# A change to a kernel

A Trainium2 kernel in Tile for eight cores. Each change is traced through the code before it is run; then its result is given, and at the end why.

## The reference

~~~python
import numpy as np
import jax
import jax.numpy as jnp
def _softmax(x, axis=-1):
    return jax.nn.softmax(x, axis=axis)
def _gelu(x):
    return jax.nn.gelu(x, approximate=True)
def _silu(x):
    return jax.nn.silu(x)
def _sigmoid(x):
    return jax.nn.sigmoid(x)
def _layernorm(x, axis=-1, eps=1e-5):
    m = jnp.mean(x, axis=axis, keepdims=True)
    v = jnp.var(x, axis=axis, keepdims=True)
    return (x - m) / jnp.sqrt(v + eps)
def _scatter_add(tgt, idx, src, axis=0):
    return tgt.at[idx].add(src)
def _segment_sum(src, seg, n):
    return jax.ops.segment_sum(src, seg, n)
kernel_name = 'mk_adj_resnorm_d2_adj_512_022de6'
def setup_float32(seed: int = 0):
    np.random.seed(seed)
    _w = jnp.asarray
    def _rec_inputs():
        import jax
        import jax.numpy as jnp
        _gk = jax.random.key(0)
        x = -0.0002928 + 1 * jax.random.normal(jax.random.fold_in(_gk, 1), (32, 512, 512), jnp.float32)
        _w = (1.0 + jnp.arange(512, dtype=jnp.float32)) ** -0.5
        _w = _w / _w.mean()
        _pij = jnp.clip(0.03125 * _w[:, None] * _w[None, :], 0.0, 1.0)
        _a = jax.random.uniform(jax.random.fold_in(_gk, 2), (512, 512)) < _pij
        _a = jnp.logical_or(_a, jnp.eye(512, dtype=bool))
        _af = _a.astype(jnp.float32)
        adj = _af
        return x, adj
    x, adj = _rec_inputs()
    def _L0_gnn_setup():
        import jax, jax.numpy as jnp
        import numpy as np
        B, N, D = (4, 2048, 512)
        H, HD = (8, 64)
        key = jax.random.key(0)
        ks = jax.random.split(key, 6)
        x = jax.random.normal(ks[0], (B, N, D), dtype=jnp.float32)
        adj = (jax.random.uniform(ks[1], (N, N)) < 0.1).astype(jnp.float32)
        adj = jnp.maximum(adj, jnp.eye(N, dtype=jnp.float32))
        s = 0.02
        Wq = jax.random.normal(ks[2], (D, H * HD), dtype=jnp.float32) * s
        Wk = jax.random.normal(ks[3], (D, H * HD), dtype=jnp.float32) * s
        Wv = jax.random.normal(ks[4], (D, H * HD), dtype=jnp.float32) * s
        bq = jnp.zeros((H * HD,), dtype=jnp.float32)
        bk = jnp.zeros((H * HD,), dtype=jnp.float32)
        bv = jnp.zeros((H * HD,), dtype=jnp.float32)
        return {'x': x, 'adj': adj, 'Wq': Wq, 'bq': bq, 'Wk': Wk, 'bk': bk, 'Wv': Wv, 'bv': bv}
    _L0_gnn_all = _L0_gnn_setup()
    _L0_gnn_in = {k: v for k, v in _L0_gnn_all.items() if k in ('Wq', 'bq', 'Wk', 'bk', 'Wv', 'bv', )}
    del _L0_gnn_all
    def _L1_gnn_setup():
        import jax, jax.numpy as jnp
        import numpy as np
        B, N, F_IN, F_OUT = (16, 2048, 512, 512)
        key = jax.random.key(0)
        k1, k2, k3 = jax.random.split(key, 3)
        x = jax.random.normal(k1, (B, N, F_IN), dtype=jnp.float32)
        adj = jax.random.uniform(k2, (N, N), dtype=jnp.float32)
        bound = np.sqrt(6.0 / F_OUT)
        weight = jax.random.uniform(k3, (F_IN, F_OUT), dtype=jnp.float32, minval=-bound, maxval=bound)
        bias = jnp.zeros((F_OUT,), dtype=jnp.float32)
        return {'x': x, 'adj': adj, 'weight': weight, 'bias': bias}
    _L1_gnn_all = _L1_gnn_setup()
    _L1_gnn_in = {k: v for k, v in _L1_gnn_all.items() if k in ('weight', 'bias', )}
    del _L1_gnn_all
    return {
        "x": x,
        "adj": adj,
        "L0_gnn_Wq": _L0_gnn_in["Wq"],
        "L0_gnn_bq": _L0_gnn_in["bq"],
        "L0_gnn_Wk": _L0_gnn_in["Wk"],
        "L0_gnn_bk": _L0_gnn_in["bk"],
        "L0_gnn_Wv": _L0_gnn_in["Wv"],
        "L0_gnn_bv": _L0_gnn_in["bv"],
        "L1_gnn_weight": _L1_gnn_in["weight"],
        "L1_gnn_bias": _L1_gnn_in["bias"],
    }
def reference_float32(x, adj, L0_gnn_Wq, L0_gnn_bq, L0_gnn_Wk, L0_gnn_bk, L0_gnn_Wv, L0_gnn_bv, L1_gnn_weight, L1_gnn_bias):
    import jax
    import jax.numpy as jnp
    def _L0_gnn_ref(x, adj, Wq, bq, Wk, bk, Wv, bv):
        import jax, jax.numpy as jnp
        import numpy as np
        B, N, D = (4, 2048, 512)
        H, HD = (8, 64)
        b, n, _ = x.shape
        q = (x @ Wq + bq).reshape(b, n, H, HD)
        k = (x @ Wk + bk).reshape(b, n, H, HD)
        v = (x @ Wv + bv).reshape(b, n, H, HD)
        scores = jnp.einsum('bihd,bjhd->bhij', q, k) / jnp.sqrt(jnp.float32(HD))
        mask = jnp.where(adj == 0, jnp.float32(-1000000000.0), jnp.float32(0.0))
        scores = scores + mask[None, None, :, :]
        weights = jax.nn.softmax(scores, axis=-1)
        out = jnp.einsum('bhij,bjhd->bihd', weights, v)
        return out.reshape(b, n, H * HD)
    def _L1_gnn_ref(x, adj, weight, bias):
        import jax, jax.numpy as jnp
        import numpy as np
        B, N, F_IN, F_OUT = (16, 2048, 512, 512)
        deg = adj.sum(axis=1)
        deg_inv_sqrt = jnp.where(deg > 0, jax.lax.rsqrt(deg), 0.0)
        norm_adj = adj * deg_inv_sqrt[:, None] * deg_inv_sqrt[None, :]
        support = jnp.einsum('bni,io->bno', x, weight)
        output = jnp.einsum('nm,bmo->bno', norm_adj, support)
        return output + bias
    x = _layernorm(x + _L0_gnn_ref(x, adj, L0_gnn_Wq, L0_gnn_bq, L0_gnn_Wk, L0_gnn_bk, L0_gnn_Wv, L0_gnn_bv), axis=-1)
    x = _layernorm(x + _L1_gnn_ref(x, adj, L1_gnn_weight, L1_gnn_bias), axis=-1)
    return x
def setup_inputs():
    return {k: jnp.asarray(v).astype(jnp.bfloat16) for k, v in setup_float32(0).items()}
def reference(**inputs):
    out = reference_float32(**{k: v.astype(jnp.float32) for k, v in inputs.items()})
    return jax.tree.map(lambda v: v.astype(jnp.bfloat16), out)
~~~

## The kernel

This version passes the check below.

~~~python
import concourse.bass as bass
import concourse.tile as tile
from concourse import mybir
from concourse.libnrt import get_dma_mask_from_physical, logical_to_physical_core_id, PhysicalAddress
from concourse.kernels.custom_comms.mesh import tile_mesh_allgather_device
from concourse.masks import make_identity
BF = mybir.dt.bfloat16
F32 = mybir.dt.float32
ALU = mybir.AluOpType
ACTF = mybir.ActivationFunctionType
ET = mybir.EngineType
NB = 4
NT = 4
NC = 4
H = 8
HD = 64
POOL_MASKS = (0, 2, 4, 10, 13)
POOL_MASKS_LAST = (0, 2, 4, 9, 11, 13)
RZ_LO, RZ_HI = 1e-15, 1e12
def input_shard_spec():
    return {"x": (("core_a", "core_b", "hbm"), None, None)}
def rank0_route(arm):
    lead = arm.logical - arm.logical % 8
    phys = logical_to_physical_core_id(lead, arm.node_id_4)
    pa = PhysicalAddress.from_phys(phys, node_id=arm.node_id_4)
    return phys, pa
def kernel(tc, ins, outs):
    nc = tc.nc
    out = outs[0]
    x, adj = ins["x"], ins["adj"]
    groups = [list(range(8))]
    from contextlib import ExitStack
    with ExitStack() as st:
        const = st.enter_context(tc.sbuf_pool(name="const", bufs=1))
        io = st.enter_context(tc.sbuf_pool(name="io", bufs=2))
        work = st.enter_context(tc.sbuf_pool(name="work", bufs=2))
        pp = st.enter_context(tc.sbuf_pool(name="pp", bufs=6))
        fbp = st.enter_context(tc.sbuf_pool(name="fbp", bufs=2))
        small = st.enter_context(tc.sbuf_pool(name="small", bufs=8))
        ps_s = st.enter_context(tc.psum_pool(name="ps_s", bufs=2))
        ps_o = st.enter_context(tc.psum_pool(name="ps_o", bufs=2))
        ps_p = st.enter_context(tc.psum_pool(name="ps_p", bufs=2))
        dram = st.enter_context(tc.tile_pool(name="dram", bufs=1, space=bass.MemoryType.DRAM))
        xs = [const.tile([128, NT, 512], BF, name=f"x{b}") for b in range(NB)]
        def xr(b):
            return x[b].rearrange("(p t) c -> p t c", t=NT)
        wt = {n: const.tile([128, NC, 512], BF, name=n) for n in
              ("L0_gnn_Wq", "L0_gnn_Wk", "L0_gnn_Wv", "L1_gnn_weight")}
        def load_w(name, eng):
            eng.dma_start(out=wt[name][:], in_=ins[name].rearrange("(k p) o -> p k o", p=128))
        adj_sb = const.tile([128, NT, 512], BF, name="adj_sb")
        bqk = const.tile([128, 2, NC], BF, name="bqk")
        bqk_f = const.tile([128, 2, NC], F32, name="bqk_f")
        bv_b = const.tile([128, 512], BF, name="bv_b")
        bg_b = const.tile([128, 512], BF, name="bg_b")
        ident = const.tile([128, 128], BF, name="ident")
        warm = const.tile([128, 512], BF, name="warm")
        mhalf = const.tile([128, NT], F32, name="mhalf")
        maskT = const.tile([128, NT, 512], BF, name="maskT")
        anT = const.tile([128, NT, 512], BF, name="anT")
        deg = const.tile([128, NT], F32, name="deg")
        dinv = const.tile([128, NT], F32, name="dinv")
        dpos = const.tile([128, NT], F32, name="dpos")
        diag = const.tile([128, NT, 128], BF, name="diag")
        rz_all = const.tile([128, NB, 4, 2, 4], F32, name="rz_all")
        actw = const.tile([128, 1], F32, name="actw")
        eps = const.tile([128, 1], F32, name="eps")
        vs = []
        for i in range(2):
            v = const.tile([128, NT, H, HD + 1], BF, name=f"v{i}")
            vs.append(v)
        okc = const.tile([128, 128], F32, name="okc")
        flag = const.tile([128, 2], F32, name="flag")
        flag_all = const.tile([128, 8, 2], F32, name="flag_all")
        cnt = const.tile([128, 1], F32, name="cnt")
        flag_sum = const.tile([128, 1], F32, name="flag_sum")
        ones = const.tile([128, 1], F32, name="ones")
        bad_i = const.tile([1, 1], mybir.dt.int32, name="bad_i")
        recv = [dram.tile([8, 128, NT * 512], BF, name=f"recv{b}") for b in range(2)]
        chunks = [(2, 0, 2), (2, 2, 4)] + [(3, t, t + 1) for t in range(NT)]
        recv_l = [const.tile([128, 7, (hi - lo) * 512], BF, name=f"recv_l{b}_{lo}") for b, lo, hi in chunks]
        fb_in = dram.tile([128, NB * NT * 512], BF, name="fb_in")
        fb_out = dram.tile([8, 128, NB * NT * 512], BF, name="fb_out")
        man = tc.manual_schedule(engines={ET.PE, ET.Activation, ET.DVE, ET.Pool, ET.SP})
        man.__enter__()
        nc.vector.memset(warm[:], 0.0)
        nc.vector.memset(mhalf[:], -0.5)
        nc.vector.memset(actw[:], 1.0)
        nc.vector.memset(eps[:], 1e-5)
        nc.vector.memset(ones[:], 1.0)
        nc.sync.dma_start(out=xs[0][:, 0:2, :], in_=xr(0)[:, 0:2, :])
        nc.scalar.dma_start(out=xs[0][:, 2:4, :], in_=xr(0)[:, 2:4, :])
        def load_w_cols(name, eng, lo, hi):
            eng.dma_start(out=wt[name][:, :, lo:hi], in_=ins[name].rearrange("(k p) o -> p k o", p=128)[:, :, lo:hi])
        load_w_cols("L0_gnn_Wq", nc.sync, 0, 256)
        load_w_cols("L0_gnn_Wk", nc.scalar, 0, 256)
        nc.sync.dma_start(out=bqk[:, 0, :], in_=ins["L0_gnn_bq"].rearrange("(k p) -> p k", p=128))
        nc.scalar.dma_start(out=bqk[:, 1, :], in_=ins["L0_gnn_bk"].rearrange("(k p) -> p k", p=128))
        make_identity(nc, ident[:])
        nc.scalar.preload_act_table_set("natural_log_exp_and_others")
        nc.sync.dma_start(out=adj_sb[:], in_=adj.rearrange("(p t) m -> p t m", t=NT))
        load_w("L0_gnn_Wv", nc.sync)
        load_w_cols("L0_gnn_Wq", nc.sync, 256, 512)
        load_w_cols("L0_gnn_Wk", nc.sync, 256, 512)
        nc.sync.dma_start(out=bv_b[:], in_=ins["L0_gnn_bv"][:].partition_broadcast(128))
        for i in range(2):
            nc.gpsimd.memset(vs[i][:, :, :, HD:HD + 1], 1.0)
        nc.sync.dma_start(out=xs[1][:], in_=xr(1))
        nc.sync.dma_start(out=bg_b[:], in_=ins["L1_gnn_bias"][:].partition_broadcast(128))
        load_w("L1_gnn_weight", nc.sync)
        nc.sync.dma_start(out=xs[2][:], in_=xr(2))
        nc.sync.dma_start(out=xs[3][:], in_=xr(3))
        pw = ps_p.tile([128, 512], F32, name="pw", tag="p")
        for i in range(6):
            nc.tensor.matmul(pw[:], warm[:, 0:128], warm[:], start=True, stop=True)
        S = [dict() for _ in range(NB)]
        def adj_deg(t):
            nc.vector.tensor_reduce(out=deg[:, t:t + 1], in_=adj_sb[:, t, :], axis=mybir.AxisListType.X, op=ALU.add)
        def adj_stats():
            nc.vector.tensor_scalar(out=dpos[:], in0=deg[:], scalar1=0.0, scalar2=None, op0=ALU.is_gt)
            nc.vector.tensor_scalar(out=dinv[:], in0=deg[:], scalar1=1e-30, scalar2=None, op0=ALU.max)
            nc.gpsimd.tensor_tensor(out=dinv[:], in0=dinv[:], in1=mhalf[:], op=ALU.pow)
            nc.vector.tensor_tensor(out=dinv[:], in0=dinv[:], in1=dpos[:], op=ALU.mult)
            for t in range(NT):
                nc.gpsimd.tensor_scalar(out=diag[:, t, :], in0=ident[:], scalar1=dinv[:, t:t + 1], scalar2=None, op0=ALU.mult)
        def adj_src(t, m):
            return adj_sb[:, t, :].rearrange("p (q m) -> p m q", m=NT)[:, m, :]
        def mask_unit(m):
            pt = ps_p.tile([128, 512], BF, name="ptT", tag="p")
            for t in range(NT):
                nc.tensor.transpose(pt[:, t * 128:(t + 1) * 128], adj_src(t, m), ident[:])
            nc.vector.tensor_scalar(out=maskT[:, m, :], in0=pt[:], scalar1=0.0, scalar2=None, op0=ALU.not_equal)
        def an_unit(m):
            pt = ps_p.tile([128, 512], F32, name="ptA", tag="p")
            for t in range(NT):
                nc.tensor.matmul(pt[:, t * 128:(t + 1) * 128], adj_src(t, m), diag[:, t, :], start=True, stop=True)
            nc.vector.tensor_scalar(out=anT[:, m, :], in0=pt[:], scalar1=dinv[:, m:m + 1], scalar2=None, op0=ALU.mult)
        def xT_unit(b, c2):
            d = S[b]
            if c2 == 0:
                d["xT"] = work.tile([128, NC, 512], BF, name="xT")
            pt = ps_p.tile([128, 2, 512], BF, name="ptx", tag="p")
            for t in range(NT):
                for c in range(2):
                    nc.tensor.transpose(pt[:, c, t * 128:(t + 1) * 128], xs[b][:, t, (2 * c2 + c) * 128:(2 * c2 + c + 1) * 128], ident[:])
            if b == 0 and c2 == 0:
                nc.scalar.copy(d["xT"][:, 0:2, :], pt[:])
            else:
                nc.vector.tensor_copy(d["xT"][:, 2 * c2:2 * c2 + 2, :], pt[:])
        def xT_dma(b):
            xT = S[b]["xT"] = work.tile([128, NC, 512], BF, name="xT")
            for t in range(NT):
                nc.sync.dma_start_transpose(out=xT[:, :, t * 128:(t + 1) * 128], in_=xr(b)[:, t, :])
        def qk_unit(b, which, m):
            d = S[b]
            w = wt["L0_gnn_Wq" if which == 0 else "L0_gnn_Wk"]
            if which == 0 and m == 0:
                d["qT"] = work.tile([128, NC, 512], BF, name="qT")
                d["kT"] = work.tile([128, NC, 512], BF, name="kT")
            dst = d["qT" if which == 0 else "kT"]
            pt = ps_p.tile([128, 512], F32, name="ptq", tag="p")
            for c in range(NC):
                nc.tensor.matmul(pt[:], w[:, c, m * 128:(m + 1) * 128], d["xT"][:, c, :], start=(c == 0), stop=(c == NC - 1))
            nc.scalar.activation(dst[:, m, :], pt[:], ACTF.Identity, bias=bqk_f[:, which, m:m + 1])
        def v_unit(b, t):
            d = S[b]
            d["v"] = vs[b % 2]
            pt = ps_p.tile([128, 512], F32, name="ptv", tag="p")
            for c in range(NC):
                nc.tensor.matmul(pt[:], d["xT"][:, c, t * 128:(t + 1) * 128], wt["L0_gnn_Wv"][:, c, :], start=(c == 0), stop=(c == NC - 1))
            nc.vector.tensor_tensor(out=d["v"][:, t, :, 0:HD], in0=pt[:].rearrange("p (h e) -> p h e", h=H),
                                    in1=bv_b[:].rearrange("p (h e) -> p h e", h=H), op=ALU.add)
        def row_stats(mv, src):
            stats = small.tile([128, 6], F32, name="stats")
            nc.vector.bn_stats(out=stats[:], in_=src)
            nc.vector.bn_aggr(out=mv, in_=stats[:])
        def rstd(mv, lo, hi):
            n = hi - lo
            lv = small.tile([128, NT], F32, name="lv")
            rs = small.tile([128, NT], F32, name="rs")
            nc.scalar.activation(lv[:, 0:n], mv[:, lo:hi, 1], ACTF.Ln, bias=eps[:])
            nc.scalar.activation(rs[:, 0:n], lv[:, 0:n], ACTF.Exp, scale=-0.5)
            return rs
        def emit_s(k):
            b, r = divmod(k, 16)
            pair, j = divmod(r, NT)
            d = S[b]
            s = d[("s", r)] = ps_s.tile([128, 2, 512], F32, name="s")
            for hh in range(2):
                lo = hh * 64
                nc.tensor.matmul(s[:, hh, :], d["kT"][lo:lo + 64, pair, j * 128:(j + 1) * 128],
                                 d["qT"][lo:lo + 64, pair, :], start=True, stop=True)
        def emit_exp(k):
            b, r = divmod(k, 16)
            p = S[b][("p", r)] = pp.tile([128, 2, 512], BF, name="p")
            nc.scalar.activation(p[:], S[b].pop(("s", r))[:], ACTF.Exp, scale=0.125)
        def emit_mask(k):
            b, r = divmod(k, 16)
            j = r % NT
            p = S[b][("p", r)]
            eng = nc.gpsimd if r in (POOL_MASKS if b + 1 < NB else POOL_MASKS_LAST) else nc.vector
            eng.tensor_tensor(out=p[:], in0=p[:], in1=maskT[:, j:j + 1, :].to_broadcast([128, 2, 512]), op=ALU.mult)
        def emit_av(k):
            b, r = divmod(k, 16)
            pair, j = divmod(r, NT)
            d = S[b]
            p = d.pop(("p", r))
            if j == 0:
                d["o"] = [ps_o.tile([128, 2, 2, HD + 1], F32, name="o") for _ in range(2)]
            for half in range(2):
                for ib in range(2):
                    i = half * 2 + ib
                    for hh in range(2):
                        nc.tensor.matmul(d["o"][half][:, ib, hh, :], p[:, hh, i * 128:(i + 1) * 128],
                                         d["v"][:, j, 2 * pair + hh, :],
                                         start=(j == 0 and ib == 0 and hh == 0), stop=(j == NT - 1 and ib == 1 and hh == 1))
        def norm(b, pair, half):
            d = S[b]
            if pair == 0 and half == 0:
                d["r"] = work.tile([128, NT, 512], BF, name="r")
                d["st1"] = small.tile([128, NT, 4, 6], F32, name="st1", bufs=2)
            o = d["o"][half]
            rz = rz_all[:, b, pair, half, :].rearrange("p (i h o) -> p i h o", i=2, h=2)
            nc.vector.reciprocal(rz, o[:, :, :, HD:HD + 1])
            dst = d["r"][:, 2 * half:2 * half + 2, pair * 128:(pair + 1) * 128].rearrange("p i (h e) -> p i h e", h=2)
            nc.vector.tensor_tensor(out=dst, in0=o[:, :, :, 0:HD], in1=rz.to_broadcast([128, 2, 2, HD]), op=ALU.mult)
        def ln1_add(b, pair, eng, lo=0, hi=NT):
            r = S[b]["r"][:, lo:hi, pair * 128:(pair + 1) * 128]
            eng.tensor_tensor(out=r, in0=r, in1=xs[b][:, lo:hi, pair * 128:(pair + 1) * 128], op=ALU.add)
        def ln1_stats(b, pair, lo=0, hi=NT):
            d = S[b]
            for t in range(lo, hi):
                nc.vector.bn_stats(out=d["st1"][:, t, pair, :], in_=d["r"][:, t, pair * 128:(pair + 1) * 128])
        def ln1_aggr(b, lo, hi):
            d = S[b]
            if lo == 0:
                d["x1"] = work.tile([128, NT, 512], BF, name="x1", bufs=1)
                d["x1b"] = work.tile([128, NT, 512], BF, name="x1b")
                d["mv1"] = small.tile([128, NT, 2], F32, name="mv1")
            for t in range(lo, hi):
                nc.vector.bn_aggr(out=d["mv1"][:, t, :], in_=d["st1"][:, t, :, :])
            d[("rs1", lo)] = rstd(d["mv1"], lo, hi)
        def ln1_norm(b, lo, hi):
            d = S[b]
            off = lo if ("rs1", lo) in d else 0
            rs = d[("rs1", off)]
            for t in range(lo, hi):
                nc.vector.tensor_scalar(out=d["x1"][:, t, :], in0=d["r"][:, t, :], scalar1=d["mv1"][:, t, 0:1],
                                        scalar2=rs[:, t - off:t - off + 1], op0=ALU.subtract, op1=ALU.mult)
                nc.gpsimd.tensor_tensor(out=d["x1b"][:, t, :], in0=d["x1"][:, t, :], in1=bg_b[:], op=ALU.add)
        def g1(b, k):
            d = S[b]
            if k == 0:
                d["uT"] = work.tile([128, NC, 512], BF, name="uT", bufs=1)
            pt = ps_p.tile([128, 512], F32, name="ptu", tag="p")
            for m in range(NT):
                nc.tensor.matmul(pt[:], d["x1"][:, m, k * 128:(k + 1) * 128], anT[:, m, :], start=(m == 0), stop=(m == NT - 1))
            nc.scalar.copy(d["uT"][:, k, :], pt[:])
        def g2_mm(b, t):
            d = S[b]
            if t == 0:
                d["y"] = io.tile([128, NT, 512], BF, name="yout")
                d["yt"] = work.tile([128, NT, 512], BF, name="yt", bufs=1)
                d["mv2"] = small.tile([128, NT, 2], F32, name="mv2")
            pt = d[("g2", t)] = ps_p.tile([128, 512], F32, name="pty", tag="p")
            for k in range(NC):
                nc.tensor.matmul(pt[:], d["uT"][:, k, t * 128:(t + 1) * 128], wt["L1_gnn_weight"][:, k, :], start=(k == 0), stop=(k == NC - 1))
        def g2_evac(b, t):
            d = S[b]
            y = d["yt"][:, t, :]
            nc.vector.tensor_tensor(out=y, in0=d.pop(("g2", t))[:], in1=d["x1b"][:, t, :], op=ALU.add)
            row_stats(d["mv2"][:, t, :], y)
        def g2_res(b, t):
            d = S[b]
            pt = d[("g2", t)] = ps_p.tile([128, 512], F32, name="pty", tag="p")
            nc.tensor.matmul(pt[:], ident[:], d["x1b"][:, t, :], start=True, stop=False)
            for k in range(NC):
                nc.tensor.matmul(pt[:], d["uT"][:, k, t * 128:(t + 1) * 128], wt["L1_gnn_weight"][:, k, :], start=False, stop=(k == NC - 1))
        def g2_res_stats(b, t):
            d = S[b]
            row_stats(d["mv2"][:, t, :], d[("g2", t)][:])
        def g2_res_norm(b, t):
            d = S[b]
            mv = d["mv2"]
            rs = rstd(mv, t, t + 1)
            nm = small.tile([128, 2], F32, name="nm2")
            nc.scalar.activation(nm[:, 0:1], mv[:, t, 0:1], ACTF.Identity, scale=-1.0)
            nc.scalar.activation(nm[:, 1:2], nm[:, 0:1], ACTF.Identity, scale=rs[:, 0:1])
            nc.scalar.activation(d["y"][:, t, :], d.pop(("g2", t))[:], ACTF.Identity, scale=rs[:, 0:1], bias=nm[:, 1:2])
        def g2(b, t):
            g2_mm(b, t)
            g2_evac(b, t)
        def ln2_rstd(b, lo, hi):
            d = S[b]
            rs = rstd(d["mv2"], lo, hi)
            nm = small.tile([128, NT], F32, name="nm")
            nc.vector.scalar_tensor_tensor(out=nm[:, 0:hi - lo], in0=d["mv2"][:, lo:hi, 0], scalar=-1.0, in1=rs[:, 0:hi - lo],
                                           op0=ALU.mult, op1=ALU.mult)
            d[("rs2", lo)] = (rs, nm)
        def ln2_norm(b, lo, hi, eng=None):
            d = S[b]
            rs, nm = d.pop(("rs2", lo))
            for t in range(lo, hi):
                if eng is None:
                    nc.scalar.activation(d["y"][:, t, :], d["yt"][:, t, :], ACTF.Identity, scale=rs[:, t - lo:t - lo + 1],
                                         bias=nm[:, t - lo:t - lo + 1])
                else:
                    eng.tensor_scalar(out=d["y"][:, t, :], in0=d["yt"][:, t, :], scalar1=d["mv2"][:, t, 0:1],
                                      scalar2=rs[:, t - lo:t - lo + 1], op0=ALU.subtract, op1=ALU.mult)
        def all_inc(arm, phys0):
            return sum(get_dma_mask_from_physical(logical_to_physical_core_id(arm.logical + r, arm.node_id_4), phys0).bit_count()
                       for r in range(1, 8))
        def send(b):
            yf = S[b]["y"][:].rearrange("p t c -> p (t c)")
            for arm in tc.SwitchCoreId([ET.Pool], n=256):
                rank = arm.logical % 8
                phys0, pa0 = rank0_route(arm)
                if rank == 0:
                    if b == 0:
                        cc.wait_entry_barrier(synchronizes=[])
                    cc.wait_inc(cc.sems[b], all_inc(arm, phys0), acquire=[recv[b][:]])
                else:
                    cc.remote_dma(recv[b][rank], yf, remote_sem=cc.sems[b], pid=pa0.pnc, routing_id=pa0.rid,
                                  dma_engine_mask=get_dma_mask_from_physical(int(arm) % 128, phys0))
            for arm in tc.SwitchCoreId([ET.SP], n=256):
                if arm.logical % 8 == 0:
                    nc.sync.dma_start(out=out[b].rearrange("(p t) c -> p (t c)", t=NT), in_=yf)
                    for r in range(1, 8):
                        nc.sync.dma_start(out=out[r * NB + b].rearrange("(p t) c -> p (t c)", t=NT), in_=recv[b][r])
        def send_chunk(b, lo, hi):
            c = chunks.index((b, lo, hi))
            sem = cc.sems[2 + c]
            y = S[b]["y"][:, lo:hi, :].rearrange("p t c -> p (t c)")
            for arm in tc.SwitchCoreId([ET.Pool], n=256):
                rank = arm.logical % 8
                phys0, pa0 = rank0_route(arm)
                if rank == 0:
                    if c == 2:
                        cc.wait_inc(sem, all_inc(arm, phys0) + 16, acquire=[recv_l[c][:], flag_all[:]])
                    else:
                        cc.wait_inc(sem, all_inc(arm, phys0), acquire=[recv_l[c][:]])
                else:
                    cc.remote_dma(recv_l[c][:, rank - 1, :], y, remote_sem=sem, pid=pa0.pnc, routing_id=pa0.rid,
                                  dma_engine_mask=get_dma_mask_from_physical(int(arm) % 128, phys0))
            dst = out.rearrange("(r b) (p t) c -> p r b (t c)", b=NB, t=NT)[:, :, b, lo * 512:hi * 512]
            for arm in tc.SwitchCoreId([ET.SP], n=256):
                if arm.logical % 8 == 0:
                    nc.sync.dma_start(out=dst[:, 0, :], in_=y)
                    nc.sync.dma_start(out=dst[:, 1:8, :], in_=recv_l[c][:])
        def flag_send():
            rz = rz_all[:].rearrange("p b q h x -> p (b q h x)")
            nc.vector.tensor_scalar(out=okc[:], in0=rz, scalar1=RZ_LO, scalar2=RZ_HI, op0=ALU.max, op1=ALU.min)
            nc.vector.tensor_tensor(out=okc[:], in0=okc[:], in1=rz, op=ALU.is_equal)
            nc.vector.tensor_reduce(out=cnt[:], in_=okc[:], axis=mybir.AxisListType.X, op=ALU.add)
            nc.vector.tensor_scalar(out=flag[:], in0=cnt[:].to_broadcast([128, 2]), scalar1=127.5, scalar2=None, op0=ALU.is_lt)
            cc.remote_dma_broadcast_einops(flag_all[:], flag[:], remote_sem=cc.sems[4], repeat="R p f -> S p R f")
        def flag_recv():
            for arm in tc.SwitchCoreId([ET.Pool], n=256):
                if arm.logical % 8 != 0:
                    cc.wait_inc(cc.sems[4], 16, acquire=[flag_all[:]])
            nc.vector.tensor_reduce(out=flag_sum[:], in_=flag_all[:, :, 0], axis=mybir.AxisListType.X, op=ALU.add)
            pt = ps_p.tile([128, 512], F32, name="ptf", tag="p")
            nc.tensor.matmul(pt[0:1, 0:1], flag_sum[:], ones[:], start=True, stop=True)
            nc.vector.tensor_copy(bad_i[:], pt[0:1, 0:1])
        def fallback():
            addm = const.tile([128, NT, 512], F32, name="addm")
            for t in range(NT):
                for m in range(NT):
                    nc.vector.tensor_scalar(out=addm[:, t, m * 128:(m + 1) * 128], in0=adj_src(t, m), scalar1=0.0, scalar2=-1e9,
                                            op0=ALU.is_equal, op1=ALU.mult)
            for b in range(NB):
                d = S[b]
                d.clear()
                for c2 in range(2):
                    xT_unit(b, c2)
                for m in range(NC):
                    qk_unit(b, 0, m)
                    qk_unit(b, 1, m)
                for t in range(NT):
                    v_unit(b, t)
                d["r"] = work.tile([128, NT, 512], BF, name="r")
                d["st1"] = small.tile([128, NT, 4, 6], F32, name="st1", bufs=2)
                for pair in range(4):
                    for t in range(NT):
                        s = ps_s.tile([128, 2, 512], F32, name="s")
                        sm = fbp.tile([128, 2, 512], F32, name="sm")
                        p = pp.tile([128, 2, 512], BF, name="p")
                        mx = small.tile([128, 2], F32, name="mx")
                        for hh in range(2):
                            lo = hh * 64
                            nc.tensor.matmul(s[:, hh, :], d["qT"][lo:lo + 64, pair, t * 128:(t + 1) * 128],
                                             d["kT"][lo:lo + 64, pair, :], start=True, stop=True)
                            nc.vector.scalar_tensor_tensor(out=sm[:, hh, :], in0=s[:, hh, :], scalar=0.125, in1=addm[:, t, :],
                                                           op0=ALU.mult, op1=ALU.add)
                        nc.vector.tensor_reduce(out=mx[:], in_=sm[:], axis=mybir.AxisListType.X, op=ALU.max)
                        nc.vector.tensor_tensor(out=sm[:], in0=sm[:], in1=mx[:].rearrange("p (h o) -> p h o", o=1).to_broadcast([128, 2, 512]),
                                                op=ALU.subtract)
                        nc.scalar.activation(p[:], sm[:], ACTF.Exp)
                        pT = pp.tile([128, 2, 512], BF, name="p")
                        pt = ps_p.tile([128, 2, 512], BF, name="ptx", tag="p")
                        for hh in range(2):
                            for j in range(NT):
                                nc.tensor.transpose(pt[:, hh, j * 128:(j + 1) * 128], p[:, hh, j * 128:(j + 1) * 128], ident[:])
                        nc.vector.tensor_copy(pT[:], pt[:])
                        o = ps_o.tile([128, 2, HD + 1], F32, name="of", tag="o")
                        for hh in range(2):
                            for j in range(NT):
                                nc.tensor.matmul(o[:, hh, :], pT[:, hh, j * 128:(j + 1) * 128], d["v"][:, j, 2 * pair + hh, :],
                                                 start=(j == 0 and hh == 0), stop=(j == NT - 1 and hh == 1))
                        rz = small.tile([128, 2, 1], F32, name="rz")
                        nc.vector.reciprocal(rz[:], o[:, :, HD:HD + 1])
                        nc.vector.tensor_tensor(out=d["r"][:, t, pair * 128:(pair + 1) * 128].rearrange("p (h e) -> p h e", h=2),
                                                in0=o[:, :, 0:HD], in1=rz[:].to_broadcast([128, 2, HD]), op=ALU.mult)
                for pair in range(4):
                    ln1_add(b, pair, nc.vector)
                    ln1_stats(b, pair)
                ln1_aggr(b, 0, NT)
                ln1_norm(b, 0, NT)
                for k in range(NC):
                    g1(b, k)
                for t in range(NT):
                    g2(b, t)
                ln2_rstd(b, 0, NT)
                ln2_norm(b, 0, NT)
                nc.sync.dma_start(out=fb_in[:, b * NT * 512:(b + 1) * NT * 512], in_=d["y"][:].rearrange("p t c -> p (t c)"))
            tile_mesh_allgather_device(tc, fb_out[:], fb_in[:], replica_groups=groups)
            for r in range(8):
                nc.sync.dma_start(out=out[r * NB:(r + 1) * NB].rearrange("b (p t) c -> p b (t c)", t=NT),
                                  in_=fb_out[r].rearrange("p (b f) -> p b f", b=NB))
        LAG = 3
        NS = 16 * NB
        from functools import partial as P
        ext = {}
        def at(slot, f):
            ext.setdefault(slot, []).append(f)
        units = {k: [] for k in range(NS + LAG)}
        def put(b, r, *us):
            units[16 * b + r].extend(us)
        d = S[0]
        d["xT"] = work.tile([128, NC, 512], BF, name="xT")
        pts = [ps_p.tile([128, 2, 512], BF, name="ptx", tag="p") for _ in range(2)]
        for th in range(2):
            for c2 in range(2):
                for c in range(2):
                    for t in (2 * th, 2 * th + 1):
                        nc.tensor.transpose(pts[c2][:, c, t * 128:(t + 1) * 128],
                                            xs[0][:, t, (2 * c2 + c) * 128:(2 * c2 + c + 1) * 128], ident[:])
        nc.vector.tensor_copy(d["xT"][:, 0:2, :], pts[0][:])
        nc.scalar.copy(d["xT"][:, 2:4, :], pts[1][:])
        nc.vector.tensor_copy(bqk_f[:], bqk[:])
        for w in range(2):
            qk_unit(0, w, 0)
        def Q(b, m):
            return P(qk_unit, b, 0, m)
        def K(b, m):
            return P(qk_unit, b, 1, m)
        def V(b, t):
            return P(v_unit, b, t)
        put(0, 0, *[P(mask_unit, m) for m in range(4)], V(0, 0))
        put(0, 1, V(0, 1), Q(0, 1))
        put(0, 2, V(0, 2), K(0, 1))
        put(0, 3, V(0, 3))
        put(0, 4, Q(0, 2))
        put(0, 5, K(0, 2))
        put(0, 6, Q(0, 3))
        put(0, 8, K(0, 3))
        at(0, P(xT_dma, 1))
        at(9, P(xT_dma, 2))
        at(24, P(xT_dma, 3))
        put(0, 10, Q(1, 0))
        put(0, 11, K(1, 0))
        put(0, 12, V(1, 0))
        put(0, 13, V(1, 1))
        put(0, 14, Q(1, 1))
        put(0, 15, K(1, 1))
        for t in range(NT):
            at(5 + 2 * t, P(adj_deg, t))
        at(12, adj_stats)
        G1 = [[P(g1, b, k) for k in range(NC)] for b in range(NB)]
        G2 = [[P(g2, b, t) for t in range(NT)] for b in range(NB)]
        put(1, 0, Q(2, 0))
        put(1, 1, V(1, 2), K(2, 0))
        put(1, 2, V(1, 3))
        for t in range(NT):
            put(1, 3 + t, P(an_unit, t))
        put(2, 0, Q(3, 0))
        put(2, 1, V(2, 2))
        put(2, 2, V(2, 3))
        put(2, 3, K(3, 0))
        for b in (1, 2):
            put(b, 4, Q(b, 2))
            put(b, 5, K(b, 2))
            put(b, 6, Q(b, 3))
            put(b, 7, K(b, 3), G1[b - 1][0])
            put(b, 8, G1[b - 1][1])
            put(b, 9, G1[b - 1][2], V(b + 1, 0))
            put(b, 10, G1[b - 1][3])
            put(b, 11, G2[b - 1][0], V(b + 1, 1))
            put(b, 12, G2[b - 1][1])
            put(b, 13, Q(b + 1, 1))
            put(b, 14, K(b + 1, 1), G2[b - 1][2])
            put(b, 15, G2[b - 1][3])
        put(3, 0, Q(3, 2))
        put(3, 1, V(3, 2))
        put(3, 2, V(3, 3))
        put(3, 3, K(3, 2))
        put(3, 4, Q(3, 3))
        put(3, 5, K(3, 3))
        put(3, 6, G1[2][0])
        put(3, 7, G1[2][1], G1[2][2])
        put(3, 8, G1[2][3])
        put(3, 9, G2[2][0], G2[2][1])
        put(3, 10, P(g2_res, 2, 2))
        put(3, 12, P(g2_res, 2, 3))
        at(59, P(g2_res_stats, 2, 2))
        at(60, P(g2_res_norm, 2, 2))
        at(61, P(g2_res_stats, 2, 3))
        at(62, P(g2_res_norm, 2, 3))
        at(64, P(send_chunk, 2, 2, 4))
        for b in range(NB):
            e = 16 * b + LAG
            for pair in range(3):
                if b + 1 == NB and pair == 2:
                    at(62, P(ln1_add, b, pair, nc.vector))
                    at(63, P(ln1_stats, b, pair))
                else:
                    at(e + 4 * pair + 4, P(ln1_add, b, pair, nc.gpsimd))
                    at(e + 4 * pair + 6, P(ln1_stats, b, pair))
            if b + 1 < NB:
                e += 16
                at(e, P(ln1_add, b, 3, nc.vector))
                at(e + 1, P(ln1_stats, b, 3))
                at(e + 1, P(ln1_aggr, b, 0, NT))
                at(e + 2, P(ln1_norm, b, 0, 2))
                at(e + (2 if b + 2 == NB else 3), P(ln1_norm, b, 2, 4))
        def run_unit(u, k):
            u()
            if u.func is g2:
                b, t = u.args
                if t % 2:
                    at(k + 1, P(ln2_rstd, b, t - 1, t + 1))
                    at(k + 2 if (b, t) != (2, 1) else k + 1, P(ln2_norm, b, t - 1, t + 1, nc.vector if (b, t) == (2, 1) else None))
                if b == 2 and t % 2:
                    at(k + 3, P(send_chunk, b, t - 1, t + 1))
                elif t == NT - 1:
                    at(k + 5, P(send, b))
        for k in range(NS + LAG):
            if k == 30:
                coll = tc.collective(replica_groups=groups, shared_outs=[flag_all[:]] + [r[:] for r in recv + recv_l], sems=2 + len(chunks))
                cc = coll.__enter__()
            if k < NS:
                if k % 2 == 0:
                    emit_s(k)
                    emit_s(k + 1)
                    emit_exp(k)
                    emit_exp(k + 1)
            if 1 <= k < NS:
                emit_mask(k - 1)
            us = units.get(k, [])
            h = (len(us) + 1) // 2
            if k % 4 == (LAG + 3) % 4:
                h = 0
            for u in us[:h]:
                run_unit(u, k)
            if k >= LAG:
                emit_av(k - LAG)
                if k % 4 == (LAG + 3) % 4 and k < NS + LAG - 1:
                    for half in range(2):
                        norm((k - LAG) // 16, (k - LAG) % 16 // 4, half)
            if k == NS - 1:
                emit_mask(k)
            for u in us[h:]:
                run_unit(u, k)
            for f in ext.get(k, []):
                f()
        b = NB - 1
        d = S[b]
        for half in range(2):
            norm(b, 3, half)
            ln1_add(b, 3, nc.vector, 2 * half, 2 * half + 2)
            ln1_stats(b, 3, 2 * half, 2 * half + 2)
            ln1_aggr(b, 2 * half, 2 * half + 2)
        for half in range(2):
            ln1_norm(b, 2 * half, 2 * half + 2)
        flag_send()
        pw = ps_p.tile([128, 512], F32, name="pw", tag="p")
        for i in range(13):
            nc.tensor.matmul(pw[:], warm[:, 0:128], warm[:], start=True, stop=True)
        d["uT"] = work.tile([128, NC, 512], BF, name="uT", bufs=1)
        accs = {}
        def g1_rows(n, part):
            if part == 0:
                accs[n] = ps_s.tile([128, 2, 512], F32, name="s")[:, 0, :].rearrange("p (k n) -> p k n", k=NC)
            acc = accs[n]
            for m in (2 * part, 2 * part + 1):
                for k in range(NC):
                    nc.tensor.matmul(acc[:, k, :], d["x1"][:, m, k * 128:(k + 1) * 128], anT[:, m, n * 128:(n + 1) * 128],
                                     start=(k == 0 and m == 0), stop=(k == NC - 1 and m == NT - 1))
            if part == 1:
                nc.scalar.copy(d["uT"][:, :, n * 128:(n + 1) * 128], acc)
        d["y"] = io.tile([128, NT, 512], BF, name="yout")
        d["mv2"] = small.tile([128, NT, 2], F32, name="mv2")
        for part in range(2):
            g1_rows(0, part)
        for t in range(NT):
            pt = ps_p.tile([128, 512], F32, name="pty", tag="p")
            nc.tensor.matmul(pt[:], ident[:], d["x1b"][:, t, :], start=True, stop=False)
            if t + 1 < NT:
                g1_rows(t + 1, 0)
            for k in range(NC):
                nc.tensor.matmul(pt[:], d["uT"][:, k, t * 128:(t + 1) * 128], wt["L1_gnn_weight"][:, k, :], start=False, stop=(k == NC - 1))
            if t + 1 < NT:
                g1_rows(t + 1, 1)
            row_stats(d["mv2"][:, t, :], pt[:])
            rs = rstd(d["mv2"], t, t + 1)
            nc.vector.tensor_scalar(out=d["y"][:, t, :], in0=pt[:], scalar1=d["mv2"][:, t, 0:1], scalar2=rs[:, 0:1],
                                    op0=ALU.subtract, op1=ALU.mult)
            send_chunk(b, t, t + 1)
        flag_recv()
        coll.__exit__(None, None, None)
        man.__exit__(None, None, None)
        bad = nc.values_load(bad_i[0:1, 0:1])
        with tc.If(bad > 0):
            fallback()
~~~

## The check

Each version is built for the chip and then run in the instruction-level simulator with its race detector on. The run must end, and the outputs must be finite and agree with the reference within bounds. A version can fail by a data race, a semaphore race, a deadlock, NaN or inf, wrong values, a read of memory that it has not written, or a refusal by the build. The simulator fills memory that was never written with NaN and refuses most reads of bytes that still belong to an earlier tile. Tile gives a tile its slot at its first write; tiles of one tag take their slots in the order in which the code first writes them, while other ready work may be reordered; a deadlock over slots is found when the kernel is built.

## Change 1, to the kernel above

~~~diff
--- before.py
+++ after.py
@@ -43,7 +43,7 @@
         dram = st.enter_context(tc.tile_pool(name="dram", bufs=1, space=bass.MemoryType.DRAM))
         xs = [const.tile([128, NT, 512], BF, name=f"x{b}") for b in range(NB)]
         def xr(b):
-            return x[b].rearrange("(p t) c -> p t c", t=NT)
+            return x[b].rearrange("(t p) c -> p t c", t=NT)
         wt = {n: const.tile([128, NC, 512], BF, name=n) for n in
               ("L0_gnn_Wq", "L0_gnn_Wk", "L0_gnn_Wv", "L1_gnn_weight")}
         def load_w(name, eng):
@@ -75,6 +75,8 @@
         cnt = const.tile([128, 1], F32, name="cnt")
         flag_sum = const.tile([128, 1], F32, name="flag_sum")
         ones = const.tile([128, 1], F32, name="ones")
+        ones_sq = const.tile([128, 128], BF, name="ones_sq")
+        dinv_row = const.tile([128, 512], BF, name="dinv_row")
         bad_i = const.tile([1, 1], mybir.dt.int32, name="bad_i")
         recv = [dram.tile([8, 128, NT * 512], BF, name=f"recv{b}") for b in range(2)]
         chunks = [(2, 0, 2), (2, 2, 4)] + [(3, t, t + 1) for t in range(NT)]
@@ -88,8 +90,10 @@
         nc.vector.memset(actw[:], 1.0)
         nc.vector.memset(eps[:], 1e-5)
         nc.vector.memset(ones[:], 1.0)
-        nc.sync.dma_start(out=xs[0][:, 0:2, :], in_=xr(0)[:, 0:2, :])
-        nc.scalar.dma_start(out=xs[0][:, 2:4, :], in_=xr(0)[:, 2:4, :])
+        nc.gpsimd.memset(ones_sq[:], 1.0)
+        xT0 = work.tile([128, NC, 512], BF, name="xT")
+        for t in range(NT):
+            nc.sync.dma_start_transpose(out=xT0[:, :, t * 128:(t + 1) * 128], in_=xr(0)[:, t, :])
         def load_w_cols(name, eng, lo, hi):
             eng.dma_start(out=wt[name][:, :, lo:hi], in_=ins[name].rearrange("(k p) o -> p k o", p=128)[:, :, lo:hi])
         load_w_cols("L0_gnn_Wq", nc.sync, 0, 256)
@@ -98,11 +102,15 @@
         nc.scalar.dma_start(out=bqk[:, 1, :], in_=ins["L0_gnn_bk"].rearrange("(k p) -> p k", p=128))
         make_identity(nc, ident[:])
         nc.scalar.preload_act_table_set("natural_log_exp_and_others")
-        nc.sync.dma_start(out=adj_sb[:], in_=adj.rearrange("(p t) m -> p t m", t=NT))
+        adj_r = adj.rearrange("(t p) m -> p t m", t=NT)
+        for t in range(NT):
+            nc.sync.dma_start_transpose(out=anT[:, :, t * 128:(t + 1) * 128], in_=adj_r[:, t, :])
         load_w("L0_gnn_Wv", nc.sync)
         load_w_cols("L0_gnn_Wq", nc.sync, 256, 512)
         load_w_cols("L0_gnn_Wk", nc.sync, 256, 512)
         nc.sync.dma_start(out=bv_b[:], in_=ins["L0_gnn_bv"][:].partition_broadcast(128))
+        nc.sync.dma_start(out=adj_sb[:], in_=adj_r)
+        nc.sync.dma_start(out=xs[0][:], in_=xr(0))
         for i in range(2):
             nc.gpsimd.memset(vs[i][:, :, :, HD:HD + 1], 1.0)
         nc.sync.dma_start(out=xs[1][:], in_=xr(1))
@@ -124,17 +132,16 @@
             for t in range(NT):
                 nc.gpsimd.tensor_scalar(out=diag[:, t, :], in0=ident[:], scalar1=dinv[:, t:t + 1], scalar2=None, op0=ALU.mult)
         def adj_src(t, m):
-            return adj_sb[:, t, :].rearrange("p (q m) -> p m q", m=NT)[:, m, :]
+            return adj_sb[:, t, m * 128:(m + 1) * 128]
         def mask_unit(m):
-            pt = ps_p.tile([128, 512], BF, name="ptT", tag="p")
-            for t in range(NT):
-                nc.tensor.transpose(pt[:, t * 128:(t + 1) * 128], adj_src(t, m), ident[:])
-            nc.vector.tensor_scalar(out=maskT[:, m, :], in0=pt[:], scalar1=0.0, scalar2=None, op0=ALU.not_equal)
-        def an_unit(m):
+            nc.vector.tensor_scalar(out=maskT[:, m, :], in0=anT[:, m, :], scalar1=0.0, scalar2=None, op0=ALU.not_equal)
+        def dinv_row_unit():
             pt = ps_p.tile([128, 512], F32, name="ptA", tag="p")
-            for t in range(NT):
-                nc.tensor.matmul(pt[:, t * 128:(t + 1) * 128], adj_src(t, m), diag[:, t, :], start=True, stop=True)
-            nc.vector.tensor_scalar(out=anT[:, m, :], in0=pt[:], scalar1=dinv[:, m:m + 1], scalar2=None, op0=ALU.mult)
+            nc.tensor.matmul(pt[:], ones_sq[:], diag[:].rearrange("p t q -> p (t q)"), start=True, stop=True)
+            nc.scalar.copy(dinv_row[:], pt[:])
+        def an_scale(m):
+            nc.vector.scalar_tensor_tensor(out=anT[:, m, :], in0=anT[:, m, :], scalar=dinv[:, m:m + 1], in1=dinv_row[:],
+                                           op0=ALU.mult, op1=ALU.mult)
         def xT_unit(b, c2):
             d = S[b]
             if c2 == 0:
@@ -154,7 +161,7 @@
         def qk_unit(b, which, m):
             d = S[b]
             w = wt["L0_gnn_Wq" if which == 0 else "L0_gnn_Wk"]
-            if which == 0 and m == 0:
+            if "qT" not in d:
                 d["qT"] = work.tile([128, NC, 512], BF, name="qT")
                 d["kT"] = work.tile([128, NC, 512], BF, name="kT")
             dst = d["qT" if which == 0 else "kT"]
@@ -324,9 +331,10 @@
                                   dma_engine_mask=get_dma_mask_from_physical(int(arm) % 128, phys0))
             for arm in tc.SwitchCoreId([ET.SP], n=256):
                 if arm.logical % 8 == 0:
-                    nc.sync.dma_start(out=out[b].rearrange("(p t) c -> p (t c)", t=NT), in_=yf)
+                    nc.sync.dma_start(out=out[b].rearrange("(t p) c -> p t c", t=NT), in_=S[b]["y"][:])
                     for r in range(1, 8):
-                        nc.sync.dma_start(out=out[r * NB + b].rearrange("(p t) c -> p (t c)", t=NT), in_=recv[b][r])
+                        nc.sync.dma_start(out=out[r * NB + b].rearrange("(t p) c -> p t c", t=NT),
+                                          in_=recv[b][r].rearrange("p (t c) -> p t c", t=NT))
         def send_chunk(b, lo, hi):
             c = chunks.index((b, lo, hi))
             sem = cc.sems[2 + c]
@@ -342,11 +350,13 @@
                 else:
                     cc.remote_dma(recv_l[c][:, rank - 1, :], y, remote_sem=sem, pid=pa0.pnc, routing_id=pa0.rid,
                                   dma_engine_mask=get_dma_mask_from_physical(int(arm) % 128, phys0))
-            dst = out.rearrange("(r b) (p t) c -> p r b (t c)", b=NB, t=NT)[:, :, b, lo * 512:hi * 512]
+            dst = out.rearrange("(r b) (t p) c -> p r b t c", b=NB, t=NT)[:, :, b, lo:hi, :]
             for arm in tc.SwitchCoreId([ET.SP], n=256):
                 if arm.logical % 8 == 0:
-                    nc.sync.dma_start(out=dst[:, 0, :], in_=y)
-                    nc.sync.dma_start(out=dst[:, 1:8, :], in_=recv_l[c][:])
+                    nc.sync.dma_start(out=dst[:, 0], in_=S[b]["y"][:, lo:hi, :])
+                    rv = recv_l[c][:].rearrange("p r (t c) -> p r t c", c=512)
+                    for t in range(lo, hi):
+                        nc.sync.dma_start(out=dst[:, 1:8, t - lo], in_=rv[:, :, t - lo])
         def flag_send():
             rz = rz_all[:].rearrange("p b q h x -> p (b q h x)")
             nc.vector.tensor_scalar(out=okc[:], in0=rz, scalar1=RZ_LO, scalar2=RZ_HI, op0=ALU.max, op1=ALU.min)
@@ -425,8 +435,9 @@
                 nc.sync.dma_start(out=fb_in[:, b * NT * 512:(b + 1) * NT * 512], in_=d["y"][:].rearrange("p t c -> p (t c)"))
             tile_mesh_allgather_device(tc, fb_out[:], fb_in[:], replica_groups=groups)
             for r in range(8):
-                nc.sync.dma_start(out=out[r * NB:(r + 1) * NB].rearrange("b (p t) c -> p b (t c)", t=NT),
-                                  in_=fb_out[r].rearrange("p (b f) -> p b f", b=NB))
+                for b in range(NB):
+                    nc.sync.dma_start(out=out[r * NB + b].rearrange("(t p) c -> p t c", t=NT),
+                                      in_=fb_out[r][:, b * NT * 512:(b + 1) * NT * 512].rearrange("p (t c) -> p t c", t=NT))
         LAG = 3
         NS = 16 * NB
         from functools import partial as P
@@ -437,18 +448,9 @@
         def put(b, r, *us):
             units[16 * b + r].extend(us)
         d = S[0]
-        d["xT"] = work.tile([128, NC, 512], BF, name="xT")
-        pts = [ps_p.tile([128, 2, 512], BF, name="ptx", tag="p") for _ in range(2)]
-        for th in range(2):
-            for c2 in range(2):
-                for c in range(2):
-                    for t in (2 * th, 2 * th + 1):
-                        nc.tensor.transpose(pts[c2][:, c, t * 128:(t + 1) * 128],
-                                            xs[0][:, t, (2 * c2 + c) * 128:(2 * c2 + c + 1) * 128], ident[:])
-        nc.vector.tensor_copy(d["xT"][:, 0:2, :], pts[0][:])
-        nc.scalar.copy(d["xT"][:, 2:4, :], pts[1][:])
+        d["xT"] = xT0
         nc.vector.tensor_copy(bqk_f[:], bqk[:])
-        for w in range(2):
+        for w in (1, 0):
             qk_unit(0, w, 0)
         def Q(b, m):
             return P(qk_unit, b, 0, m)
@@ -456,7 +458,9 @@
             return P(qk_unit, b, 1, m)
         def V(b, t):
             return P(v_unit, b, t)
-        put(0, 0, *[P(mask_unit, m) for m in range(4)], V(0, 0))
+        put(0, 0, V(0, 0))
+        for m in range(4):
+            mask_unit(m)
         put(0, 1, V(0, 1), Q(0, 1))
         put(0, 2, V(0, 2), K(0, 1))
         put(0, 3, V(0, 3))
@@ -481,8 +485,9 @@
         put(1, 0, Q(2, 0))
         put(1, 1, V(1, 2), K(2, 0))
         put(1, 2, V(1, 3))
+        put(1, 3, P(dinv_row_unit))
         for t in range(NT):
-            put(1, 3 + t, P(an_unit, t))
+            at(20 + t, P(an_scale, t))
         put(2, 0, Q(3, 0))
         put(2, 1, V(2, 2))
         put(2, 2, V(2, 3))
~~~

### Trace

1. Diff in order.
   - `xr`: node order becomes `(t p)`.
   - New const tiles: `ones_sq` [128,128] BF (256 B) and `dinv_row` [128,512] BF (1024 B).
   - The two `xs[0]` loads become four transposing DMAs into `xT0` (tag `xT`, 2 slots); `xs[0]` is loaded later.
   - `adj` is transposed by DMA into `anT`; `adj_sb` is loaded later as `(t p)`.
   - `adj_src` becomes a plain column slice; `mask_unit` reads `anT`.
   - `an_unit` is replaced by `dinv_row_unit` (tag `p`, one bank) and `an_scale` (in place on `anT`).
   - `qk_unit` allocates `qT`/`kT` on first use.
   - Output stores in `send`, `send_chunk` and `fallback` use `(t p)`.
   - The prologue PE transposes go away; K is computed before Q.
   - `mask_unit` calls are emitted directly; `an_scale` is put at slots 20 to 23 in `ext`.

2. Layout. With `(t p)`, partition p of tile t is node 128t+p. `xT0[:, :, t*128:(t+1)*128]` receives `xr(0)[:, t, :]` transposed, so token column n is node n. `anT[p, m, n]` = adj[n, 128m+p]. Key block j of `kT` holds nodes 128j+p, and `maskT[:, j, :]` is indexed by key partition and query column, so the mask agrees. In `fallback`, `adj_src(t, m)` gives adj[128t+p, 128m+q], matching query tile t and key block m. The order is consistent.

3. Output stores. For chunk (2,0,2), `dst` is [128, 8, 2, 512]; `dst[:, 0]` is [128,2,512] and matches `S[b]["y"][:, 0:2, :]`. `dst[:, 1:8, t - lo]` is [128,7,512] and matches `rv[:, :, t - lo]`. For (3,3,4), `rv` is [128,7,1,512] and index 0 is used. In `send`, `recv[b][r]` [128,2048] is viewed as [128,4,512]. The partition dimension stays first on the SBUF side. These close.

4. DMA transposes. All eight early ones are issued by `nc.sync`, so they form one stream; the Trainium skill (DMA page) warns about two transposing streams on different queues, which does not arise. Dtype is BF, partition count 128, destinations in SBUF at offsets that are multiples of 256 B. The cross-core traffic opens at `k == 30`, after `xT_dma(3)` at slot 24; Tile also keeps transposes apart from remote sends. Closed.

5. First writers. Is `xs[0]` read before its later load? Its readers are `ln1_add(0, ...)`, first at slot 3+4=7, and `fallback`; both follow the load in program order, so Tile adds the wait. `adj_sb` is first read by `adj_deg(0)` at slot 5. `ones_sq` is written by the Pool memset and `diag` by `adj_stats` at slot 12; `dinv_row_unit` runs at slot 19. `dinv_row` is written there and read at slot 20. `ident` is still made before `diag`. All are written first.

6. `qk_unit`: for b=0, K comes first with `"qT" not in d`, so both tiles are allocated; Q then finds them. For b=1, Q(1,0) at slot 10 allocates. `fallback` clears `d`, so it allocates again. The tags are separate, with two slots each. `xT0` is the first `xT` writer, and b=1 at slot 0 is the second. The order stands.

7. Legality. `dinv_row_unit`: stationary [128,128] BF, moving [128,512] BF, output 512 F32, exactly one 2 KiB bank. The sum over p' of diag[p', t, q] has one nonzero term, so `dinv_row[:, 128t+q]` is dinv of node 128t+q on all partitions. ScalarE evacuates it. `an_scale` on VectorE has SBUF inputs both at partition 0 and a [128,1] F32 scalar. Legal.

8. Space. Const in bytes with 32 B padding: xs and weights 32768; `adj_sb` 4096; biases 64+2048; `ident` 256; `warm` 1024; `maskT`/`anT` 8192; `diag` 1024; `rz_all` 512; v tiles 8320; `okc` 512; the small consts 32+96+64+224=416; `recv_l` 57344; `addm` 8192; the new tiles 1280. That totals 126048. io 8192, work 53248, pp 12288, fbp 8192, small 3072. The sum is 211040, against about 208 KiB usable by the SBUF page of the Trainium skill. It fits by about 1,800 B.

9. `anT` as mask source and then scaled in place. `mask_unit` for m = 0..3 is emitted before the main loop, so its reads precede every `an_scale` write; the in-place write waits for them. maskT is unaffected.

10. Does every reader of the scaled `anT` follow all four `an_scale` calls? The calls are `at(20 + t, P(an_scale, t))`: m=0 at slot 20, m=1 at 21, m=2 at 22, m=3 at 23. The first reader is placed by `put(b, 7, K(b, 3), G1[b - 1][0])` with b=1, so slot 16+7=23. Inside slot k the loop runs `us[:h]`, `emit_av`, `us[h:]`, and only at the end `for f in ext.get(k, []): f()`.

11. Slot 23 by hand: `us` = [K(1,3), g1(0,0)], so h = 1. 23 % 4 = 3, while (LAG+3) % 4 = 2, so h stays 1. K(1,3) runs, then `emit_av(20)`, then g1(0,0), then ext: `an_scale(3)`. In g1(0,0) the loop `for m in range(NT)` multiplies by `anT[:, m, :]`; m=0..2 are scaled, but m=3 still holds raw 0/1 adjacency. Tile sees the read first and the write second: it orders the write after the read, so there is no race, only a stale value. The removed `an_unit` calls sat at units 19 to 22, all before slot 23. g1(0,1) at slot 24 and every later g1 see scaled data.

12. Size of the error. `uT[:, 0, :]` of batch 0 on every core sums neighbours 384..511 with weight 1 instead of dinv·dinv. Those nodes have expected degree near 10, so their dinv is about 0.3 and the product is at most around 0.1: those terms are about ten times too large or more. 128 of 512 contraction rows of `uT` are affected, and G2 spreads them into all 512 output columns through weights of standard deviation about 0.06. The resulting error in y is of order 1 for many rows, beside a unit-scale `x1b`; the second layernorm does not remove it. A quarter of the output (b=0 of each core) is wrong. The values stay finite.

13. Weighing. Space, legality, first writers and ordering close; the margin of about 1,800 B is the riskiest of those. Step 11 is fixed by program order and met on every schedule. The forecast is finite but wrong values.

Verdict before the run: it gives wrong values (chance of passing: 4 in 100).

### Result

The version gave wrong values.

~~~text
AssertionError: relative error 3.208689e-01 > 2e-2
assert 0.32086885879370053 < 0.02
~~~

## Trying a fix

Step 11 found this fault: `at(20 + t, P(an_scale, t))` lets g1(0,0) read the unscaled fourth block at slot 23, and the relative error 3.208689e-01 exceeds 2e-2. All four scalings must precede that read; starting at slot 19, after `dinv_row_unit`, supplies this.

~~~diff
--- before.py
+++ after.py
@@ -488,5 +488,5 @@
         put(1, 3, P(dinv_row_unit))
         for t in range(NT):
-            at(20 + t, P(an_scale, t))
+            at(19 + t, P(an_scale, t))
         put(2, 0, Q(3, 0))
         put(2, 1, V(2, 2))
~~~

The scalings fall at the ends of slots 19 to 22, so g1(0,0) at slot 23 reads four scaled blocks. In slot 19 `dinv_row_unit` runs among the units, before `ext`, so `dinv_row` is written first. VectorE then waits on ScalarE's copy, which needs only earlier work, so no cycle forms. Space is unchanged. A smaller layout or rounding error hidden by the large one remains the main risk, and a slight one. Chance of passing: 93 in 100.

The patched version passed the check.

The pass confirms that the last scaling has to be traced before the read in `g1(0,0)`, and that the layout, stores and space hold in the check, save for the values of `fallback`, which runs only if `bad > 0` and which no printed message shows to have run; it says nothing of a chip, where the patched version was not run. The patch cures the fault by order alone and gives up only the one-slot gap between `dinv_row_unit` and the first scaling. Moving `G1[0][0]` to slot 24, ahead of `G1[0][1]`, would be another place to mend; it must stay ahead, since `g1` makes `uT` at `k == 0`.

## Why change 1 failed

Tile derives its waits from the order in which the code traces the accesses, so a write traced after a read waits for that read and cannot supply it. Here `an_scale(3)` is traced after `g1(0,0)` within slot 23. Before the change, each `an_unit` wrote its slice from the unit lists, in slots earlier than the first `g1`. A chip would be harmed too: it would execute the same ordered stale read.

The trace in hindsight. The forecast was right. Steps 10 and 11 decided it, by placing `an_scale(3)` and `g1(0,0)` in the same slot and reading the order inside the slot. Step 12's count of 128 rows out of 512 holds.

Its degree near 10 and its error of order 1 were estimates, and no run measured either. The patched version keeps the layout, stores, tiles and space of steps 2, 3, 7 and 8, and its pass settles those doubts for the check, apart from what step 2 says of `fallback`.

To carry over. When producer work moves from a unit list to a list run at the end of the same slot, compare its last slot with the first consumer's slot and the order inside that slot; Tile keeps whatever order is traced, even if the value is stale.
